# A change to a kernel

A Trainium2 kernel in raw Bass. Each change is traced through the code before it is run; then its result is given, and at the end why.

## The inputs

From the reference program:

~~~python
kernel_name = 'mk_vit_tower_d1_tok_img512_r4_bfeb8d'
~~~

The reference program's inputs, by name, type and shape:

~~~text
x: float32 [64, 1, 128, 128]
L0_tok_W1_w: float32 [128, 256]
L0_tok_W1_b: float32 [128]
L0_tok_W1_sw: float32 [128, 256]
L0_tok_W1_sb: float32 [128]
L0_tok_W2_w: float32 [128, 256]
L0_tok_W2_b: float32 [128]
L0_tok_W2_sw: float32 [128, 256]
L0_tok_W2_sb: float32 [128]
L0_tok_W3_w: float32 [128, 128]
L0_tok_W3_b: float32 [128]
L0_tok_eps_in1: float32 [256]
L0_tok_eps_out1: float32 [128]
L0_tok_eps_in2: float32 [256]
L0_tok_eps_out2: float32 [128]
L0_attn_W_qkv: float32 [128, 256]
L0_attn_W_proj: float32 [128, 128]
L0_attn_b_proj: float32 [128]
L0_ffn_expert_sel: float32 [32, 128]
L0_ffn_keys: float32 [32, 128, 128]
L0_ffn_values: float32 [32, 128, 128]
~~~

## The kernel

This version passes the check below. Parts that the changes do not touch are left out, as marked.

~~~python
from contextlib import ExitStack
import concourse.bass as bass
from concourse import mybir
F32 = mybir.dt.float32
BF16 = mybir.dt.bfloat16
I32 = mybir.dt.int32
U32 = mybir.dt.uint32
ALU = mybir.AluOpType
ACT = mybir.ActivationFunctionType
AX_X = mybir.AxisListType.X
P = 128
def vit_tower_kernel(nc, x_t, w_t, sw_t, w_cols, w3_t, bias_rows, w_qv, w_out, sel_t, keys, values,
                     pos, out):
    HALVES, _, T = x_t.shape
    SEQS, L, D = out.shape
    HID = w_t.shape[-1]
    HEADS, HD = 8, D // 8
    E = keys.shape[1]
    TILES = T // P
    GT = 4
    GROUPS = TILES // GT
    GTOK = GT * P
    GSEQ = GTOK // L
    GB = (3, 3, 2)
    BLOCKS = len(GB)
    BT = tuple(GT * n for n in GB)
    BTM = max(BT)
    LAST = tuple(sum(GB[:b + 1]) - 1 for b in range(BLOCKS))
    FIRST = tuple(GT * (LAST[b] + 1) - BT[b] for b in range(BLOCKS))
    assert LAST[-1] == GROUPS - 1
    SCH = tuple(-(-(2 * bt + E - 1) // GT) for bt in BT)
    CHUNKS = sum(SCH)
    KR = 4
    COMBINE_AT = 20
# ... lines 35 to 40 left out
    HP = 32
    VW = HD + 1
    VROW = 3 * 2 * VW + 64
    assert L == 64 and D == 128 and HID == 128 and HALVES == 2
    EPS = 1e-5
    V_BANK = (6,) * (BLOCKS - 2) + (2, 3)
    N_BANK = (5,) * (BLOCKS - 2) + (1, 5)
    ROW_BANK, HID_BANK, Y_BANK = 0, 4, 2
    def x2_at(g):
        return 0 if g == GROUPS - 1 else 1
    def bank_of(g):
        return 6 if g == GROUPS - 1 else 7
# ... lines 53 to 58 left out
    def block_of(t):
        return max(b for b in range(BLOCKS) if t >= FIRST[b])
    xg_dram = [nc.dram_tensor(f"xg_rows{b}", [SCH[b] * GTOK, D], F32, kind="Internal").ap()
               for b in range(BLOCKS)]
    y_dram = [nc.dram_tensor(f"y_rows{b}", [SCH[b] * GTOK, D], F32, kind="Internal").ap()
               for b in range(BLOCKS)]
    with ExitStack() as ctx:
        def sb(name, shape, dt=F32):
            return ctx.enter_context(nc.sbuf_tensor(name, shape, dt))
        def sem(name):
            return ctx.enter_context(nc.semaphore(name))
        banks = [ctx.enter_context(nc.psum_tensor(f"bank{i}", [P, 512], F32)) for i in range(8)]
# ... lines 71 to 74 left out
        ident = sb("ident", [P, P])
# ... lines 76 to 104 left out
        pos_u = sb("pos_u", [P, 2, TILES], U32)
        etab = sb("etab", [1, BLOCKS, P], I32)
        bmaxsq = sb("bmaxsq", [P, TILES])
        seqmax = sb("seqmax", [TILES // 2, 3, 2])
        seqmax_b = sb("seqmax_b", [TILES // 2, P])
        XS = 2 * T
        arena_a = sb("arena_a", [P, XS])
        xT = arena_a[:, :].rearrange("p (f t) -> p f t", f=2)
        bT = arena_a[:, 0:2 * 2 * GTOK].rearrange("p (u f t) -> p u f t", u=2, f=2)
        probs = arena_a[:, 2 * 2 * GTOK:2 * 2 * GTOK + 4 * GTOK].rearrange("p (r t f j) -> p r t f j", r=4, t=GT, f=2)
        arena_b = sb("arena_b", [P, 10 * 1024 + 512])
        mish = arena_b[:, 0:2 * 4 * GTOK].rearrange("p (u k t) -> p u k t", u=2, k=4)
        XR = 6
        o = 8 * GTOK
        xg = arena_a[:, o:o + XR * GTOK].rearrange("p (u t d) -> p u t d", u=XR, t=GT)
        o += XR * GTOK
        xgT = arena_a[:, o:o + 2 * GTOK].rearrange("p (u t) -> p u t", u=2)
        assert o + 2 * GTOK <= XS
        keyc = sb("keyc", [P, KR, GT, HID])
        hexT = sb("hexT", [P, 2, GTOK])
        yb = sb("yb", [P, 2, GT, D])
        o = 0
        def part(n):
            nonlocal o
            o += n
            return arena_b[:, o - n:o]
        xnT = part(2 * GTOK).rearrange("p (u t) -> p u t", u=2)
        sq = part(GTOK)
        aT = part(2 * 2 * GTOK).rearrange("p (u f t) -> p u f t", u=2, f=2)
        o_sb = part(2 * GTOK).rearrange("p (u t b j d) -> p u t b j d", u=2, t=GT, b=2, j=4)
        o = 2 * 6 * GTOK
        vbd = part(2 * GT * 2 * VROW).rearrange("p (u t b v) -> p u t b v", u=2, t=GT, b=2)
        x2T = part(2 * GTOK).rearrange("p (u t) -> p u t", u=2)
        oT = x2T
        a_tok = sb("a_tok", [P, 2, GT, HEADS, HP])
# ... lines 140 to 144 left out
        mv = sb("mv", [P, 2, GT, 2])
        veps = sb("veps", [P, 2, GT])
        rstd = sb("rstd", [P, 2, GT])
        all_mv = sb("all_mv", [P, TILES, 2])
        sel = sb("sel", [P, 2, GT, E])
        minus_w = sb("minus_w", [P, GT, 2])
        m8 = sb("m8", [P, GT, 8])
# ... lines 152 to 160 left out
        YR, OR = 8, 4
# ... lines 162 to 177 left out
        S = {n: sem(n) for n in names}
# ... lines 179 to 230 left out
        def _(pool):
# ... lines 232 to 246 left out
            pool.tensor_tensor(f_abs[:, :], f_abs[:, :], half[:, 0:6], ALU.pow).then_inc(S["s_powed"], 1)
            def ln1_rstd(n):
                pool.wait_ge(S["ln_eps"], n + 1)
                pool.tensor_tensor(rstd[:, n % 2], veps[:, n % 2], mhalf[:, :], ALU.pow).then_inc(S["ln_rstd"], 1)
            def add_bproj(n):
                pool.wait_ge(S["ln_xn"], GT * (n + 1))
                ts = slice(GT * n, GT * n + GT)
                pool.tensor_tensor(h[:, ts], h[:, ts], bias_b[:, 1].unsqueeze(1).to_broadcast([P, GT, D]), ALU.add)\
                    .then_inc(S["hb_done"], 1)
# ... lines 256 to 265 left out
                    pool.memset(vbd[r, u, :, b, 0:HEADS * VW].rearrange("p t (h v) -> p t h v", v=VW)[:, :, :, HD:VW],
                                1.0).then_inc(S["s_bg"], 1)
            pool.wait_ge(S["s_bg"], 5)
            for n in range(GROUPS):
                ln1_rstd(n)
                if n >= 1:
                    add_bproj(n - 1)
            add_bproj(GROUPS - 1)
            def scatter(b, t, k):
                pool.indirect_dma_start(
                    xg_dram[b], bass.IndirectOffsetOnAxis(ap=pos_u[:, k, t:t + 1], axis=0),
                    xn[:, t, :], None).then_inc(S[f"scat{b}"], 16)
# ... lines 278 to 287 left out
                    for t in range(at, at + BT[b] // 2):
                        for k in range(2):
                            scatter(b, t, k)
            for t in range(TILES):
                if t in FIRST:
                    n = sum(SCH[:block_of(t) + 1])
                    pool.wait_ge(S["y_st0"], 16 * -(-n // 2))
# ... lines 295 to 300 left out
        def _(act):
            def gate_in(n):
                u = n % 2
                act.wait_ge(S["lin_ps"], 2 * n + 1)
                if n >= 2:
                    act.wait_ge(S["m_gi"], n - 1)
                    act.wait_ge(S["m_min"], n - 1)
                act.activation(mish[:, u, 0], banks[2 + 2 * u][:, :], ACT.Identity, bias=bn_col[:, 0:1])\
                   .then_inc(S["m_gate"], 1)
            def gate_exp(n):
                u = n % 2
                act.wait_ge(S["m_min"], n + 1)
                act.activation(mish[:, u, 2], mish[:, u, 2], ACT.Exp).then_inc(S["m_exp"], 1)
            def gate_square(n):
                u = n % 2
                act.wait_ge(S["m_exp"], n + 1)
                act.activation(mish[:, u, 2], mish[:, u, 2], ACT.Square, bias=ones_f[:, 0:1]).then_inc(S["m_square"], 1)
            def gate_log(n):
                u = n % 2
                act.wait_ge(S["m_square"], n + 1)
                act.activation(mish[:, u, 2], mish[:, u, 2], ACT.Ln, bias=ones_f[:, 0:1]).then_inc(S["m_log"], 1)
            def gate_recip(n):
                u = n % 2
                act.wait_ge(S["m_log"], n + 1)
                act.activation(mish[:, u, 2], mish[:, u, 2], ACT.Exp, scale=-1.0).then_inc(S["m_rec"], 1)
            def ln1_apply(n):
                act.wait_ge(S["ln_shift"], n + 1)
                for t in range(GT):
                    act.activation(xn[:, GT * n + t], h[:, GT * n + t], ACT.Identity, bias=shift[:, n % 2, t:t + 1],
                                   scale=rstd[:, n % 2, t:t + 1]).then_inc(S["ln_xn"], 1)
# ... lines 331 to 334 left out
                act.activation(eo_diag[:, a], ident[:, :], ACT.Copy, scale=f_abs[:, a:a + 1]).then_inc(S["s_diag"], 1)
            act.wait_ge(S["s_ones"], 3)
            act.wait_ge(S["s_wn"], 5)
            for n in range(GROUPS + 1):
                if n < GROUPS:
                    gate_in(n)
                if n >= 1:
                    gate_log(n - 1)
                if n < GROUPS:
                    gate_exp(n)
                if n >= 1:
                    gate_recip(n - 1)
                if n < GROUPS:
                    gate_square(n)
                if n >= 3:
                    ln1_apply(n - 3)
            def e_xT(g):
                act.wait_ge(S["xT_in_psum"], g + 1)
                if g >= 2:
                    act.wait_ge(S["qv_in_psum"], GT * (g - 1))
                act.activation(xnT[:, g % 2], banks[0][:, :], ACT.Copy).then_inc(S["xT_copied"], 1)
            def qv_half(q):
                return banks[1 + q][:, :].rearrange("p (t a h d) -> p t a h d", t=2, a=2, h=HEADS)
            def e_sq(g, q):
                if g >= 1:
                    act.wait_ge(S["q_norms"], g)
                act.wait_ge(S["qv_in_psum"], GT * g + 2 * q + 2)
                act.activation(sq[:, 256 * q:256 * q + 256].rearrange("p (t x) -> p t x", t=2),
                               qv_half(q)[:, :, 0].rearrange("p t h d -> p t (h d)"), ACT.Square).then_inc(S["q_squared"], 1)
            def e_q(g, q):
                if g == 0 and q == 0:
                    act.wait_ge(S["tok_zero"], 3)
                if g >= 2:
                    act.wait_ge(S["aT_in_psum"], 2 * (g - 1))
                    act.wait_ge(S["b_rows_done"], 3 * (g - 1))
                act.activation(a_tok[:, g % 2, 2 * q:2 * q + 2, :, 0:HD], qv_half(q)[:, :, 0], ACT.Copy)\
                   .then_inc(S["q_copied"], 1)
            def e_v(g, q):
                if g == 0 and q == 0:
# ... lines 374 to 376 left out
                for b in range(2):
                    r = slice(L * b, L * b + L)
                    act.activation(
                        vbd[r, g % 2, 2 * q:2 * q + 2, b, 0:HEADS * VW]
                        .rearrange("p t (h v) -> p t h v", v=VW)[:, :, :, 0:HD],
                        qv_half(q)[r, :, 1], ACT.Copy).then_inc(S["v_copied"], 1)
            def e_a(g):
                u = g % 2
                act.wait_ge(S["norm_products"], g + 1)
                act.activation(c8[:, u, 1], c8[:, u, 0], ACT.Ln, bias=tiny[:, 0:1]).then_inc(S["root_first"], 1)
                act.wait_ge(S["root_first"], 2 * g + 1)
                act.activation(c8[:, u, 1], c8[:, u, 1], ACT.Exp, scale=0.5).then_inc(S["root_first"], 1)
# ... lines 389 to 394 left out
            def e_aT(g, f):
                act.wait_ge(S["aT_in_psum"], 2 * g + f + 1)
                if g >= 2:
                    act.wait_ge(S["scores_ready"], 2 * (g - 1))
                act.activation(aT[:, g % 2, f], banks[1 + f][:, :], ACT.Copy).then_inc(S["aT_copied"], 1)
            def e_bT(g):
                act.wait_ge(S["bT_in_psum"], 2 * g + 2)
                if g >= 2:
                    act.wait_ge(S["scores_ready"], 2 * (g - 1))
                act.activation(bT[:, g % 2, 1], banks[1][:, :], ACT.Copy).then_inc(S["bT_high_copied"], 1)
            def e_rstd2(g):
                act.wait_ge(S["ln2_eps"], g + 1)
                if g >= 2:
                    act.wait_ge(S["ln2_xn"], GT * (g - 1))
                act.activation(rstd[:, g % 2], veps[:, g % 2], ACT.Ln).then_inc(S["ln2_log"], 1)
                act.wait_ge(S["ln2_log"], g + 1)
                act.activation(rstd[:, g % 2], rstd[:, g % 2], ACT.Exp, scale=-0.5).then_inc(S["ln2_rstd"], 1)
            def e_oT(g):
                act.wait_ge(S["oT_in_psum"], g + 1)
                act.activation(oT[:, 0], banks[bank_of(g)][:, :], ACT.Copy).then_inc(S["oT_copied"], 1)
# ... lines 415 to 420 left out
                    act.wait_ge(S["sel_plus_one"], g)
                act.activation(sel[:, 0].rearrange("p t e -> p (t e)"), banks[bank_of(g)][:, 0:GT * E], ACT.Exp, scale=-1.0)\
                   .then_inc(S["sel_exp"], 1)
            act.wait_ge(S["m_u"], GROUPS - 1)
            e_xT(0)
            ln1_apply(GROUPS - 2)
            for q in range(2):
                e_sq(0, q)
            for q in range(2):
                e_q(0, q)
                e_v(0, q)
            e_a(0)
            ln1_apply(GROUPS - 1)
            e_aT(0, 0)
            e_aT(0, 1)
            e_bT(0)
            for g in range(GROUPS - 1):
                nxt, old = True, g >= 1
                if old:
                    e_oT(g - 1)
# ... lines 441 to 464 left out
                    e_sel(g - 1)
                if nxt:
                    e_bT(g + 1)
            def f_xT(n):
                act.wait_ge(S["rowsT_in_psum"], n + 1)
                if n >= 2:
                    act.wait_ge(S["hidden_ps"], n - 1)
# ... lines 472 to 488 left out
            G = GROUPS - 1
# ... lines 490 to 527 left out
        def _(dve):
# ... lines 529 to 563 left out
            def gate_min(n):
                u = n % 2
                dve.wait_ge(S["m_gate"], n + 1)
                if n >= 2:
                    dve.wait_ge(S["m_u"], n - 1)
                dve.tensor_scalar(mish[:, u, 2], mish[:, u, 0], 20.0, None, ALU.min).then_inc(S["m_min"], 1)
            def gate_inner(n):
                u = n % 2
                dve.wait_ge(S["lin_ps"], 2 * n + 2)
                if n == 0:
                    dve.wait_ge(S["s_wn"], 5)
                if n >= 2:
                    dve.wait_ge(S["m_u"], n - 1)
                dve.scalar_tensor_tensor(out=mish[:, u, 1], in0=banks[3 + 2 * u][:, :], scalar=bn_col[:, 1:2],
                                         in1=mish[:, u, 0], op0=ALU.add, op1=ALU.mult).then_inc(S["m_gi"], 1)
            def gate_out(n):
                u = n % 2
                dve.wait_ge(S["m_rec"], n + 1)
                dve.wait_ge(S["m_gi"], n + 1)
                if n >= 2:
                    dve.wait_ge(S["w3_ps"], n - 1)
                dve.scalar_tensor_tensor(out=mish[:, u, 3], in0=mish[:, u, 2], scalar=0.5, in1=mish[:, u, 1],
                                         op0=ALU.subtract, op1=ALU.mult).then_inc(S["m_u"], 1)
            def ln1_add(n):
                u = n % 2
                ts = slice(GT * n, GT * n + GT)
                if n == 0:
                    dve.wait_ge(S["s_wn"], 6)
                dve.wait_ge(S["w3_ps"], n + 1)
                dve.scalar_tensor_tensor(out=h[:, ts], in0=banks[6 + u][:, :].rearrange("p (t d) -> p t d", t=GT),
                                         scalar=-2.0, in1=base[:, :].unsqueeze(1).to_broadcast([P, GT, D]),
                                         op0=ALU.mult, op1=ALU.add).then_inc(S["h_done"], 1)
# ... lines 596 to 609 left out
            def ln1_shift(n):
                u = n % 2
                dve.wait_ge(S["ln_rstd"], n + 1)
                if n >= 2:
                    dve.wait_ge(S["ln_xn"], GT * (n - 1))
                dve.scalar_tensor_tensor(out=shift[:, u],
                                         in0=all_mv[:, GT * n:GT * n + GT, 0:1].rearrange("p t a -> p (t a)"),
                                         scalar=-1.0, in1=rstd[:, u], op0=ALU.mult, op1=ALU.mult)\
                   .then_inc(S["ln_shift"], 1)
            def seq_norms(i):
                v, ve, vr = (seqmax[:, k] for k in range(3))
                dve.wait_ge(S["n2_ps"], i + 1)
                dve.tensor_reduce(v, banks[(1, 7)[i]][0:TILES // 2, 0:P].rearrange("p (b l) -> p b l", b=2), AX_X, ALU.max)\
                   .then_inc(S["bm_s"], 1)
                dve.wait_ge(S["bm_s"], 4 * i + 1)
                dve.tensor_scalar(ve, v, EPS, None, ALU.add).then_inc(S["bm_s"], 1)
                dve.wait_ge(S["bm_s"], 4 * i + 2)
                dve.reciprocal(vr, ve).then_inc(S["bm_s"], 1)
                dve.wait_ge(S["bm_s"], 4 * i + 3)
                dve.scalar_tensor_tensor(out=seqmax_b[:, :].rearrange("p (b l) -> p b l", b=2),
                                         in0=v.unsqueeze(2).to_broadcast([TILES // 2, 2, L]), scalar=float(D),
                                         in1=vr.unsqueeze(2).to_broadcast([TILES // 2, 2, L]),
                                         op0=ALU.mult, op1=ALU.mult).then_inc(S["bm_s"], 1)
            def seq_norms_out(i):
                dve.wait_ge(S["bm_ps"], i + 1)
                dve.tensor_copy(bmaxsq[:, TILES // 2 * i:TILES // 2 * (i + 1)], banks[(1, 7)[i]][:, P:P + TILES // 2])\
                   .then_inc(S["bm_dve"], 1)
            def d_v(g):
                u = g % 2
                dve.wait_ge(S["q_squared"], 2 * g + 2)
# ... lines 640 to 645 left out
                    dve.wait_ge(S["aT_in_psum"], 2 * (g - 1))
                dve.tensor_copy(a_tok[:, u, :, :, HD:HD + 1].rearrange("p t h x -> p (t h) x"),
                                v8[:, u].unsqueeze(2)).then_inc(S["q_rows_done"], 1)
            for n in range(GROUPS + 2):
                if n < GROUPS:
                    gate_min(n)
                if 1 <= n <= GROUPS:
                    gate_inner(n - 1)
                if n >= 2:
                    ln1_add(n - 2)
                if n >= 3:
                    ln1_shift(n - 3)
                if 1 <= n <= GROUPS:
                    gate_out(n - 1)
                if n >= 2:
                    ln1_stats(n - 2)
                if n == GROUPS // 2 + 2:
                    seq_norms(0)
                if n == GROUPS // 2 + 3:
                    seq_norms_out(0)
            def d_cx(g):
                u = g % 2
                dve.wait_ge(S["seq_norm_ps"], g + 1)
                if g % (GROUPS // 2) == 0:
                    dve.wait_ge(S["bm_dve"], g // (GROUPS // 2) + 1)
                dve.tensor_tensor(c8[:, u, 0].rearrange("p (t h) -> p t h", t=GT),
                                  banks[0][:, 0:GT * HEADS].rearrange("p (t h) -> p t h", t=GT),
                                  bmaxsq[:, GT * g:GT * g + GT].unsqueeze(2).to_broadcast([P, GT, HEADS]),
                                  ALU.mult).then_inc(S["norm_products"], 1)
# ... lines 675 to 694 left out
            def d_bT(g):
                dve.wait_ge(S["bT_in_psum"], 2 * g + 1)
                if g >= 2:
                    dve.wait_ge(S["scores_ready"], 2 * (g - 1))
                dve.tensor_copy(bT[:, g % 2, 0], banks[0][:, :]).then_inc(S["bT_low_copied"], 1)
# ... lines 700 to 710 left out
            def d_ln2(g):
# ... lines 712 to 721 left out
                for t in range(GT):
                    dve.bn_aggr(mv[:, u, t, :], stats[:, t, :]).then_inc(S["ln2_mv"], 1)
                dve.wait_ge(S["ln2_mv"], GT * (g + 1))
                dve.tensor_scalar(veps[:, u], mv[:, u, :, 1:2].rearrange("p t a -> p (t a)"), EPS, None, ALU.add)\
                   .then_inc(S["ln2_eps"], 1)
            def d_ln2_apply(g):
                dve.wait_ge(S["ln2_rstd"], g + 1)
                for t in range(GT):
                    dve.tensor_scalar(xn[:, GT * g + t], h[:, GT * g + t], mv[:, g % 2, t, 0:1],
                                      rstd[:, g % 2, t:t + 1], ALU.subtract, ALU.mult).then_inc(S["ln2_xn"], 1)
            def d_top(g):
                dve.wait_ge(S["sel_exp"], g + 1)
                dve.tensor_scalar(sel[:, 1], sel[:, 0], -1.0, 1.0, ALU.mult, ALU.subtract).then_inc(S["sel_plus_one"], 1)
# ... lines 735 to 782 left out
            def key_copy(n):
# ... lines 784 to 790 left out
                    skip_runtime_bounds_check_because="1 to E of the E experts begin at or before a unit, and d_etab takes one off")
                for t, e in enumerate(experts):
                    dve.tensor_copy(keyc[:, n % KR, t:t + 1, :], keys_sb[:, bass.ds(e, 1), :]).then_inc(S["keys_copied"], 1)
            d_v(0)
            d_cx(0)
            ln1_shift(GROUPS - 1)
            d_cc(0)
            d_bT(0)
            for g in range(GROUPS - 1):
                nxt, old = True, g >= 1
                if g - 2 in LAST:
                    b = LAST.index(g - 2)
# ... lines 803 to 808 left out
                    d_ln2(g - 1)
                if nxt:
                    d_v(g + 1)
                if old:
                    d_ln2_apply(g - 1)
                if nxt:
                    d_cx(g + 1)
                d_o(g, 0)
                if nxt:
                    d_cc(g + 1)
                d_o(g, 1)
                if nxt:
                    d_bT(g + 1)
                if old:
                    d_top(g - 1)
                if g == 0:
                    seq_norms(1)
                    seq_norms_out(1)
            def combine(t):
                g = t // GT
                dve.wait_ge(S[f"gat{t % YR}"], 32 * (t // YR + 1))
# ... lines 830 to 836 left out
            G = GROUPS - 1
# ... lines 838 to 862 left out
        def _(pe):
            def linear(n):
                u = n % 2
                pe.wait_ge(S[f"ld_x{n}"], 16)
                for a in range(2):
                    if n >= 2:
                        pe.wait_ge(S["m_gate" if a == 0 else "m_gi"], n - 1)
                    for f in range(2):
                        mm = pe.matmul(banks[2 + 2 * u + a][:, :], wn_t[:, a, f, :],
                                       xT[:, f, GTOK * n:GTOK * n + GTOK], start=(f == 0), stop=(f == 1))
                    mm.then_inc(S["lin_ps"], 1)
            def embed(n):
                u = n % 2
                pe.wait_ge(S["m_u"], n + 1)
                if n >= 2:
                    pe.wait_ge(S["h_done"], n - 1)
                for t in range(GT):
                    mm = pe.matmul(banks[6 + u][:, D * t:D * t + D], mish[:, u, 3, P * t:P * t + P], w3T[:, :],
                                   start=True, stop=True)
                mm.then_inc(S["w3_ps"], 1)
# ... lines 883 to 895 left out
            def t_qv(g):
                pe.wait_ge(S["xT_copied"], g + 1)
                pe.wait_ge(S["ld_attn"], 16 * 4)
                if g >= 1:
                    pe.wait_ge(S["bT_high_copied"], g)
                    pe.wait_ge(S["aT_copied"], 2 * g)
                for t in range(GT):
                    pe.matmul(banks[1 + t // 2][:, 256 * (t % 2):256 * (t % 2) + 256], xnT[:, g % 2, P * t:P * t + P],
                              wqv[:, :], start=True, stop=True)\
                      .then_inc(S["qv_in_psum"], 1)
            def t_a2(g):
                pe.wait_ge(S["q_norms"], g + 1)
                pe.wait_ge(S["xT_copied"], g + 1)
                pe.matmul(banks[0][:, 0:GT * HEADS], seq_ones[:, :], v8[:, g % 2], start=True, stop=True)\
                  .then_inc(S["seq_norm_ps"], 1)
            def t_at(g, f):
                pe.wait_ge(S["q_rows_done"], g + 1)
                pe.wait_ge(S["q_copied"], 2 * (g + 1))
                pe.wait_ge(S["v_copied"], GT * g + 2 * f + 2)
                for t in range(GT):
                    mm = pe.transpose(banks[1 + f][:, P * t:P * t + P],
                                      a_tok[:, g % 2, t, 4 * f:4 * f + 4, :].rearrange("p h x -> p (h x)"),
                                      ident[:, :])
                mm.then_inc(S["aT_in_psum"], 1)
            def t_bt(g, f):
                pe.wait_ge(S["b_rows_done"], 3 * (g + 1))
                pe.wait_ge(S["aT_copied"], 2 * g + 1)
                for t in range(GT):
                    mm = pe.transpose(banks[f][:, P * t:P * t + P],
                                      b_tok[:, g % 2, t, 4 * f:4 * f + 4, :].rearrange("p h x -> p (h x)"),
                                      ident[:, :])
                mm.then_inc(S["bT_in_psum"], 1)
            def t_s(g, p):
                if p == 0:
                    pe.wait_ge(S["bT_low_copied"], g + 1)
                    pe.wait_ge(S["bT_high_copied"], g + 1)
                    pe.wait_ge(S["aT_copied"], 2 * (g + 1))
# ... lines 933 to 959 left out
                mm.then_inc(S["heads_in_psum"], 1)
            def t_ot(g):
                if g == 0:
                    pe.wait_ge(S["bm_dve"], 2)
                pe.wait_ge(S["heads_done"], 2 * (g + 1))
                if g == GROUPS - 1:
                    pe.wait_ge(S["probs_ready"], 4 * GROUPS)
# ... lines 967 to 1027 left out
                pe.matmul(n_ps[0:1, P:2 * P], ecol[:, 0:1], ident[:, :], start=True, stop=True)\
                  .then_inc(S["tile_expert_ps"], 1)
            def t_n2(i):
                pe.wait_ge(S["ln_mv"], TILES // 2 * (i + 1))
                pe.transpose(banks[(1, 7)[i]][0:TILES // 2, 0:P],
                             all_mv[:, TILES // 2 * i:TILES // 2 * (i + 1), 1:2].rearrange("p t a -> p (t a)"), ident[:, :])\
                  .then_inc(S["n2_ps"], 1)
            def t_bm(i):
                pe.wait_ge(S["bm_s"], 4 * (i + 1))
                pe.transpose(banks[(1, 7)[i]][:, P:P + TILES // 2], seqmax_b[:, :], ident[0:TILES // 2, 0:TILES // 2])\
                  .then_inc(S["bm_ps"], 1)
            for n in range(GROUPS + 2):
                if n < GROUPS:
                    linear(n)
                if n >= 2:
                    embed(n - 2)
                if n == GROUPS // 2 + 2:
                    t_n2(0)
                if n == GROUPS // 2 + 3:
                    t_bm(0)
                if n == GROUPS:
                    t_x(0)
            pe.wait_ge(S["m_gate"], GROUPS - 1)
            pe.wait_ge(S["bm_dve"], 1)
            t_qv(0)
            t_a2(0)
            t_at(0, 0)
            t_at(0, 1)
            t_bt(0, 0)
            t_bt(0, 1)
            for g in range(GROUPS - 1):
                nxt, old = True, g >= 1
                if old:
                    t_ot(g - 1)
# ... lines 1062 to 1064 left out
                    t_count(LAST.index(g - 2))
                    t_before(LAST.index(g - 2))
                t_s(g, 0)
                if g - 2 in LAST:
                    t_first(LAST.index(g - 2))
                    t_row(LAST.index(g - 2))
                if old:
                    t_y(g - 1)
                if nxt:
                    t_qv(g + 1)
                t_s(g, 1)
                if g == 0:
                    t_n2(1)
                t_o(g, 0)
                if nxt:
                    t_a2(g + 1)
                    t_at(g + 1, 0)
                if old:
                    t_x2(g - 1)
                t_o(g, 1)
                if nxt:
                    t_at(g + 1, 1)
                if old:
                    t_l(g - 1)
                if nxt:
                    t_bt(g + 1, 0)
                    t_bt(g + 1, 1)
                if g == 0:
                    t_bm(1)
            def f_tp(n):
                pe.wait_ge(S[f"xg_l{n % XR}"], 16 * (n // XR + 1))
                if n == 0:
# ... lines 1097 to 1131 left out
            G = GROUPS - 1
# ... lines 1133 to 1173 left out
def kernel(**inputs):
# ... lines 1175 to 1178 left out
    seqs, _, high, wide = a["x"].shape
# ... lines 1180 to 1211 left out
    args = [nc.dram_tensor(k, v.shape, mybir.dt.from_np(v.dtype), kind="ExternalInput").ap()
            for k, v in arrays.items()]
    args.append(nc.dram_tensor("tokens_out", (seqs, tokens, emb), F32, kind="ExternalOutput").ap())
# ... lines 1215 to 1218 left out
~~~

## The check

Each version is built for the chip and then run in the instruction-level simulator with its race detector on. The run must end, and the outputs must be finite and agree with the reference within bounds. A version can fail by a data race, a semaphore race, a deadlock, NaN or inf, wrong values, a read of memory that it has not written, or a refusal by the build. The simulator fills memory that was never written with NaN and refuses most reads of bytes that still belong to an earlier tile. The race detector takes semaphore waits and drains, with what follows from them, as order. Queue order serves between TensorE's matmuls and transposes, except in the row-tile case below; on another engine it does not order a compute instruction's write after an earlier compute instruction's read, whatever the distance. It also counts as data races, when nothing orders them, two engines on one PSUM bank and 32-partition quadrant, reads included; two matmuls from different row tiles of one tiling mode into one bank and quadrant; and two Pool instructions in which different Q7 cores both read or both write the same 16 partitions, the cores being counted from each operand's start partition. A wait on an engine's compute instruction covers its earlier compute instructions. Most reads of SBUF or PSUM bytes last written under another tensor's name are refused, padding included.

## Change 1, to the kernel above

~~~diff
--- before.py
+++ after.py
@@ -43,9 +43,13 @@
     VROW = 3 * 2 * VW + 64
     assert L == 64 and D == 128 and HID == 128 and HALVES == 2
     EPS = 1e-5
+    NORMS = ((0, 8, 1, 0), (8, 12, 7, 0), (20, 12, 0, P))
+    NORM_GROUPS = tuple(first // GT for first, _, _, _ in NORMS)
     V_BANK = (6,) * (BLOCKS - 2) + (2, 3)
     N_BANK = (5,) * (BLOCKS - 2) + (1, 5)
     ROW_BANK, HID_BANK, Y_BANK = 0, 4, 2
+    def qv_bank(g, q):
+        return (1, 0 if g == 0 else 2)[q]
     def x2_at(g):
         return 0 if g == GROUPS - 1 else 1
     def bank_of(g):
@@ -105,14 +109,14 @@
         pos_u = sb("pos_u", [P, 2, TILES], U32)
         etab = sb("etab", [1, BLOCKS, P], I32)
         bmaxsq = sb("bmaxsq", [P, TILES])
-        seqmax = sb("seqmax", [TILES // 2, 3, 2])
-        seqmax_b = sb("seqmax_b", [TILES // 2, P])
+        seqmax = sb("seqmax", [12, 3, 2])
+        seqmax_b = sb("seqmax_b", [12, P])
         XS = 2 * T
         arena_a = sb("arena_a", [P, XS])
         xT = arena_a[:, :].rearrange("p (f t) -> p f t", f=2)
         bT = arena_a[:, 0:2 * 2 * GTOK].rearrange("p (u f t) -> p u f t", u=2, f=2)
         probs = arena_a[:, 2 * 2 * GTOK:2 * 2 * GTOK + 4 * GTOK].rearrange("p (r t f j) -> p r t f j", r=4, t=GT, f=2)
-        arena_b = sb("arena_b", [P, 10 * 1024 + 512])
+        arena_b = sb("arena_b", [P, 25 * GTOK + 96])
         mish = arena_b[:, 0:2 * 4 * GTOK].rearrange("p (u k t) -> p u k t", u=2, k=4)
         XR = 6
         o = 8 * GTOK
@@ -120,10 +124,13 @@
         o += XR * GTOK
         xgT = arena_a[:, o:o + 2 * GTOK].rearrange("p (u t) -> p u t", u=2)
         assert o + 2 * GTOK <= XS
-        keyc = sb("keyc", [P, KR, GT, HID])
-        hexT = sb("hexT", [P, 2, GTOK])
-        yb = sb("yb", [P, 2, GT, D])
-        o = 0
+        keyc = arena_b[:, 0:KR * GTOK].rearrange("p (u t d) -> p u t d", u=KR, t=GT)
+        o = KR * GTOK
+        hexT = arena_b[:, o:o + 2 * GTOK].rearrange("p (u t) -> p u t", u=2)
+        o += 2 * GTOK
+        yb = arena_b[:, o:o + 2 * GTOK].rearrange("p (u t d) -> p u t d", u=2, t=GT)
+        o += 2 * GTOK
+        assert o == 2 * 4 * GTOK
         def part(n):
             nonlocal o
             o += n
@@ -132,7 +139,6 @@
         sq = part(GTOK)
         aT = part(2 * 2 * GTOK).rearrange("p (u f t) -> p u f t", u=2, f=2)
         o_sb = part(2 * GTOK).rearrange("p (u t b j d) -> p u t b j d", u=2, t=GT, b=2, j=4)
-        o = 2 * 6 * GTOK
         vbd = part(2 * GT * 2 * VROW).rearrange("p (u t b v) -> p u t b v", u=2, t=GT, b=2)
         x2T = part(2 * GTOK).rearrange("p (u t) -> p u t", u=2)
         oT = x2T
@@ -145,6 +151,8 @@
         mv = sb("mv", [P, 2, GT, 2])
         veps = sb("veps", [P, 2, GT])
         rstd = sb("rstd", [P, 2, GT])
+        veps2 = sb("veps2", [P, 2, GT])
+        rstd2 = sb("rstd2", [P, 2, GT])
         all_mv = sb("all_mv", [P, TILES, 2])
         sel = sb("sel", [P, 2, GT, E])
         minus_w = sb("minus_w", [P, GT, 2])
@@ -247,6 +255,8 @@
             pool.tensor_tensor(f_abs[:, :], f_abs[:, :], half[:, 0:6], ALU.pow).then_inc(S["s_powed"], 1)
             def ln1_rstd(n):
                 pool.wait_ge(S["ln_eps"], n + 1)
+                if n >= 2:
+                    pool.wait_ge(S["ln_xn"], GT * (n - 1))
                 pool.tensor_tensor(rstd[:, n % 2], veps[:, n % 2], mhalf[:, :], ALU.pow).then_inc(S["ln_rstd"], 1)
             def add_bproj(n):
                 pool.wait_ge(S["ln_xn"], GT * (n + 1))
@@ -266,11 +276,14 @@
                     pool.memset(vbd[r, u, :, b, 0:HEADS * VW].rearrange("p t (h v) -> p t h v", v=VW)[:, :, :, HD:VW],
                                 1.0).then_inc(S["s_bg"], 1)
             pool.wait_ge(S["s_bg"], 5)
-            for n in range(GROUPS):
+            for n in range(5):
                 ln1_rstd(n)
-                if n >= 1:
+                if 1 <= n <= 3:
                     add_bproj(n - 1)
-            add_bproj(GROUPS - 1)
+            for n in range(5, GROUPS):
+                ln1_rstd(n)
+                add_bproj(n - 2)
+            add_bproj(GROUPS - 2)
             def scatter(b, t, k):
                 pool.indirect_dma_start(
                     xg_dram[b], bass.IndirectOffsetOnAxis(ap=pos_u[:, k, t:t + 1], axis=0),
@@ -288,6 +301,8 @@
                     for t in range(at, at + BT[b] // 2):
                         for k in range(2):
                             scatter(b, t, k)
+                if b == 0:
+                    add_bproj(GROUPS - 1)
             for t in range(TILES):
                 if t in FIRST:
                     n = sum(SCH[:block_of(t) + 1])
@@ -335,39 +350,26 @@
                 act.activation(eo_diag[:, a], ident[:, :], ACT.Copy, scale=f_abs[:, a:a + 1]).then_inc(S["s_diag"], 1)
             act.wait_ge(S["s_ones"], 3)
             act.wait_ge(S["s_wn"], 5)
-            for n in range(GROUPS + 1):
-                if n < GROUPS:
-                    gate_in(n)
-                if n >= 1:
-                    gate_log(n - 1)
-                if n < GROUPS:
-                    gate_exp(n)
-                if n >= 1:
-                    gate_recip(n - 1)
-                if n < GROUPS:
-                    gate_square(n)
-                if n >= 3:
-                    ln1_apply(n - 3)
             def e_xT(g):
                 act.wait_ge(S["xT_in_psum"], g + 1)
                 if g >= 2:
                     act.wait_ge(S["qv_in_psum"], GT * (g - 1))
                 act.activation(xnT[:, g % 2], banks[0][:, :], ACT.Copy).then_inc(S["xT_copied"], 1)
-            def qv_half(q):
-                return banks[1 + q][:, :].rearrange("p (t a h d) -> p t a h d", t=2, a=2, h=HEADS)
+            def qv_half(g, q):
+                return banks[qv_bank(g, q)][:, :].rearrange("p (t a h d) -> p t a h d", t=2, a=2, h=HEADS)
             def e_sq(g, q):
                 if g >= 1:
                     act.wait_ge(S["q_norms"], g)
                 act.wait_ge(S["qv_in_psum"], GT * g + 2 * q + 2)
                 act.activation(sq[:, 256 * q:256 * q + 256].rearrange("p (t x) -> p t x", t=2),
-                               qv_half(q)[:, :, 0].rearrange("p t h d -> p t (h d)"), ACT.Square).then_inc(S["q_squared"], 1)
+                               qv_half(g, q)[:, :, 0].rearrange("p t h d -> p t (h d)"), ACT.Square).then_inc(S["q_squared"], 1)
             def e_q(g, q):
                 if g == 0 and q == 0:
                     act.wait_ge(S["tok_zero"], 3)
                 if g >= 2:
                     act.wait_ge(S["aT_in_psum"], 2 * (g - 1))
                     act.wait_ge(S["b_rows_done"], 3 * (g - 1))
-                act.activation(a_tok[:, g % 2, 2 * q:2 * q + 2, :, 0:HD], qv_half(q)[:, :, 0], ACT.Copy)\
+                act.activation(a_tok[:, g % 2, 2 * q:2 * q + 2, :, 0:HD], qv_half(g, q)[:, :, 0], ACT.Copy)\
                    .then_inc(S["q_copied"], 1)
             def e_v(g, q):
                 if g == 0 and q == 0:
@@ -379,7 +381,7 @@
                     act.activation(
                         vbd[r, g % 2, 2 * q:2 * q + 2, b, 0:HEADS * VW]
                         .rearrange("p t (h v) -> p t h v", v=VW)[:, :, :, 0:HD],
-                        qv_half(q)[r, :, 1], ACT.Copy).then_inc(S["v_copied"], 1)
+                        qv_half(g, q)[r, :, 1], ACT.Copy).then_inc(S["v_copied"], 1)
             def e_a(g):
                 u = g % 2
                 act.wait_ge(S["norm_products"], g + 1)
@@ -406,9 +408,9 @@
                 act.wait_ge(S["ln2_eps"], g + 1)
                 if g >= 2:
                     act.wait_ge(S["ln2_xn"], GT * (g - 1))
-                act.activation(rstd[:, g % 2], veps[:, g % 2], ACT.Ln).then_inc(S["ln2_log"], 1)
+                act.activation(rstd2[:, g % 2], veps2[:, g % 2], ACT.Ln).then_inc(S["ln2_log"], 1)
                 act.wait_ge(S["ln2_log"], g + 1)
-                act.activation(rstd[:, g % 2], rstd[:, g % 2], ACT.Exp, scale=-0.5).then_inc(S["ln2_rstd"], 1)
+                act.activation(rstd2[:, g % 2], rstd2[:, g % 2], ACT.Exp, scale=-0.5).then_inc(S["ln2_rstd"], 1)
             def e_oT(g):
                 act.wait_ge(S["oT_in_psum"], g + 1)
                 act.activation(oT[:, 0], banks[bank_of(g)][:, :], ACT.Copy).then_inc(S["oT_copied"], 1)
@@ -421,19 +423,35 @@
                     act.wait_ge(S["sel_plus_one"], g)
                 act.activation(sel[:, 0].rearrange("p t e -> p (t e)"), banks[bank_of(g)][:, 0:GT * E], ACT.Exp, scale=-1.0)\
                    .then_inc(S["sel_exp"], 1)
-            act.wait_ge(S["m_u"], GROUPS - 1)
-            e_xT(0)
-            ln1_apply(GROUPS - 2)
-            for q in range(2):
-                e_sq(0, q)
-            for q in range(2):
-                e_q(0, q)
-                e_v(0, q)
+            for n in range(GROUPS - 1):
+                gate_in(n)
+                if n >= 1:
+                    gate_log(n - 1)
+                gate_exp(n)
+                if n >= 1:
+                    gate_recip(n - 1)
+                gate_square(n)
+                if 3 <= n <= 5:
+                    ln1_apply(n - 3)
+                if n == 5:
+                    e_xT(0)
+            e_sq(0, 0)
+            e_sq(0, 1)
+            e_q(0, 0)
+            e_q(0, 1)
+            gate_in(GROUPS - 1)
+            e_v(0, 0)
+            gate_log(GROUPS - 2)
+            e_v(0, 1)
+            gate_exp(GROUPS - 1)
+            gate_recip(GROUPS - 2)
             e_a(0)
-            ln1_apply(GROUPS - 1)
+            gate_square(GROUPS - 1)
             e_aT(0, 0)
             e_aT(0, 1)
+            gate_log(GROUPS - 1)
             e_bT(0)
+            gate_recip(GROUPS - 1)
             for g in range(GROUPS - 1):
                 nxt, old = True, g >= 1
                 if old:
@@ -465,6 +483,8 @@
                     e_sel(g - 1)
                 if nxt:
                     e_bT(g + 1)
+                if g + 3 < GROUPS:
+                    ln1_apply(g + 3)
             def f_xT(n):
                 act.wait_ge(S["rowsT_in_psum"], n + 1)
                 if n >= 2:
@@ -617,23 +637,24 @@
                                          scalar=-1.0, in1=rstd[:, u], op0=ALU.mult, op1=ALU.mult)\
                    .then_inc(S["ln_shift"], 1)
             def seq_norms(i):
-                v, ve, vr = (seqmax[:, k] for k in range(3))
+                first, n, bank, c = NORMS[i]
+                v, ve, vr = (seqmax[0:n, k] for k in range(3))
                 dve.wait_ge(S["n2_ps"], i + 1)
-                dve.tensor_reduce(v, banks[(1, 7)[i]][0:TILES // 2, 0:P].rearrange("p (b l) -> p b l", b=2), AX_X, ALU.max)\
+                dve.tensor_reduce(v, banks[bank][0:n, c:c + P].rearrange("p (b l) -> p b l", b=2), AX_X, ALU.max)\
                    .then_inc(S["bm_s"], 1)
                 dve.wait_ge(S["bm_s"], 4 * i + 1)
                 dve.tensor_scalar(ve, v, EPS, None, ALU.add).then_inc(S["bm_s"], 1)
                 dve.wait_ge(S["bm_s"], 4 * i + 2)
                 dve.reciprocal(vr, ve).then_inc(S["bm_s"], 1)
                 dve.wait_ge(S["bm_s"], 4 * i + 3)
-                dve.scalar_tensor_tensor(out=seqmax_b[:, :].rearrange("p (b l) -> p b l", b=2),
-                                         in0=v.unsqueeze(2).to_broadcast([TILES // 2, 2, L]), scalar=float(D),
-                                         in1=vr.unsqueeze(2).to_broadcast([TILES // 2, 2, L]),
+                dve.scalar_tensor_tensor(out=seqmax_b[0:n, :].rearrange("p (b l) -> p b l", b=2),
+                                         in0=v.unsqueeze(2).to_broadcast([n, 2, L]), scalar=float(D),
+                                         in1=vr.unsqueeze(2).to_broadcast([n, 2, L]),
                                          op0=ALU.mult, op1=ALU.mult).then_inc(S["bm_s"], 1)
             def seq_norms_out(i):
+                first, n, bank, c = NORMS[i]
                 dve.wait_ge(S["bm_ps"], i + 1)
-                dve.tensor_copy(bmaxsq[:, TILES // 2 * i:TILES // 2 * (i + 1)], banks[(1, 7)[i]][:, P:P + TILES // 2])\
-                   .then_inc(S["bm_dve"], 1)
+                dve.tensor_copy(bmaxsq[:, first:first + n], banks[bank][:, c + P:c + P + n]).then_inc(S["bm_dve"], 1)
             def d_v(g):
                 u = g % 2
                 dve.wait_ge(S["q_squared"], 2 * g + 2)
@@ -646,28 +667,11 @@
                     dve.wait_ge(S["aT_in_psum"], 2 * (g - 1))
                 dve.tensor_copy(a_tok[:, u, :, :, HD:HD + 1].rearrange("p t h x -> p (t h) x"),
                                 v8[:, u].unsqueeze(2)).then_inc(S["q_rows_done"], 1)
-            for n in range(GROUPS + 2):
-                if n < GROUPS:
-                    gate_min(n)
-                if 1 <= n <= GROUPS:
-                    gate_inner(n - 1)
-                if n >= 2:
-                    ln1_add(n - 2)
-                if n >= 3:
-                    ln1_shift(n - 3)
-                if 1 <= n <= GROUPS:
-                    gate_out(n - 1)
-                if n >= 2:
-                    ln1_stats(n - 2)
-                if n == GROUPS // 2 + 2:
-                    seq_norms(0)
-                if n == GROUPS // 2 + 3:
-                    seq_norms_out(0)
             def d_cx(g):
                 u = g % 2
                 dve.wait_ge(S["seq_norm_ps"], g + 1)
-                if g % (GROUPS // 2) == 0:
-                    dve.wait_ge(S["bm_dve"], g // (GROUPS // 2) + 1)
+                if g in NORM_GROUPS:
+                    dve.wait_ge(S["bm_dve"], NORM_GROUPS.index(g) + 1)
                 dve.tensor_tensor(c8[:, u, 0].rearrange("p (t h) -> p t h", t=GT),
                                   banks[0][:, 0:GT * HEADS].rearrange("p (t h) -> p t h", t=GT),
                                   bmaxsq[:, GT * g:GT * g + GT].unsqueeze(2).to_broadcast([P, GT, HEADS]),
@@ -722,13 +726,13 @@
                 for t in range(GT):
                     dve.bn_aggr(mv[:, u, t, :], stats[:, t, :]).then_inc(S["ln2_mv"], 1)
                 dve.wait_ge(S["ln2_mv"], GT * (g + 1))
-                dve.tensor_scalar(veps[:, u], mv[:, u, :, 1:2].rearrange("p t a -> p (t a)"), EPS, None, ALU.add)\
+                dve.tensor_scalar(veps2[:, u], mv[:, u, :, 1:2].rearrange("p t a -> p (t a)"), EPS, None, ALU.add)\
                    .then_inc(S["ln2_eps"], 1)
             def d_ln2_apply(g):
                 dve.wait_ge(S["ln2_rstd"], g + 1)
                 for t in range(GT):
                     dve.tensor_scalar(xn[:, GT * g + t], h[:, GT * g + t], mv[:, g % 2, t, 0:1],
-                                      rstd[:, g % 2, t:t + 1], ALU.subtract, ALU.mult).then_inc(S["ln2_xn"], 1)
+                                      rstd2[:, g % 2, t:t + 1], ALU.subtract, ALU.mult).then_inc(S["ln2_xn"], 1)
             def d_top(g):
                 dve.wait_ge(S["sel_exp"], g + 1)
                 dve.tensor_scalar(sel[:, 1], sel[:, 0], -1.0, 1.0, ALU.mult, ALU.subtract).then_inc(S["sel_plus_one"], 1)
@@ -791,11 +795,36 @@
                     skip_runtime_bounds_check_because="1 to E of the E experts begin at or before a unit, and d_etab takes one off")
                 for t, e in enumerate(experts):
                     dve.tensor_copy(keyc[:, n % KR, t:t + 1, :], keys_sb[:, bass.ds(e, 1), :]).then_inc(S["keys_copied"], 1)
+            for n in range(GROUPS - 1):
+                gate_min(n)
+                if n >= 1:
+                    gate_inner(n - 1)
+                if n >= 2:
+                    ln1_add(n - 2)
+                if n >= 3:
+                    ln1_shift(n - 3)
+                if n >= 1:
+                    gate_out(n - 1)
+                if n >= 2:
+                    ln1_stats(n - 2)
+                if n == 4:
+                    seq_norms(0)
+                if n == 5:
+                    seq_norms_out(0)
+            gate_inner(GROUPS - 2)
             d_v(0)
+            gate_min(GROUPS - 1)
+            ln1_add(GROUPS - 3)
             d_cx(0)
-            ln1_shift(GROUPS - 1)
+            gate_inner(GROUPS - 1)
             d_cc(0)
+            gate_out(GROUPS - 2)
             d_bT(0)
+            seq_norms(1)
+            gate_out(GROUPS - 1)
+            ln1_add(GROUPS - 2)
+            seq_norms_out(1)
+            ln1_shift(4)
             for g in range(GROUPS - 1):
                 nxt, old = True, g >= 1
                 if g - 2 in LAST:
@@ -809,21 +838,31 @@
                     d_ln2(g - 1)
                 if nxt:
                     d_v(g + 1)
+                if g == 0:
+                    ln1_add(GROUPS - 1)
+                if 1 <= g <= 3:
+                    ln1_shift(g + 4)
                 if old:
                     d_ln2_apply(g - 1)
                 if nxt:
                     d_cx(g + 1)
+                if g == 3:
+                    seq_norms(2)
                 d_o(g, 0)
+                if g == 3:
+                    seq_norms_out(2)
                 if nxt:
                     d_cc(g + 1)
                 d_o(g, 1)
+                if g == 1:
+                    ln1_stats(GROUPS - 1)
                 if nxt:
                     d_bT(g + 1)
+                if g == 0:
+                    ln1_stats(GROUPS - 3)
+                    ln1_stats(GROUPS - 2)
                 if old:
                     d_top(g - 1)
-                if g == 0:
-                    seq_norms(1)
-                    seq_norms_out(1)
             def combine(t):
                 g = t // GT
                 dve.wait_ge(S[f"gat{t % YR}"], 32 * (t // YR + 1))
@@ -876,6 +915,8 @@
                 pe.wait_ge(S["m_u"], n + 1)
                 if n >= 2:
                     pe.wait_ge(S["h_done"], n - 1)
+                if n == GROUPS - 1:
+                    pe.wait_ge(S["bm_dve"], 2)
                 for t in range(GT):
                     mm = pe.matmul(banks[6 + u][:, D * t:D * t + D], mish[:, u, 3, P * t:P * t + P], w3T[:, :],
                                    start=True, stop=True)
@@ -896,22 +937,29 @@
             def t_qv(g):
                 pe.wait_ge(S["xT_copied"], g + 1)
                 pe.wait_ge(S["ld_attn"], 16 * 4)
+                if g == 0:
+                    pe.wait_ge(S["bm_dve"], 1)
                 if g >= 1:
                     pe.wait_ge(S["bT_high_copied"], g)
                     pe.wait_ge(S["aT_copied"], 2 * g)
                 for t in range(GT):
-                    pe.matmul(banks[1 + t // 2][:, 256 * (t % 2):256 * (t % 2) + 256], xnT[:, g % 2, P * t:P * t + P],
+                    pe.matmul(banks[qv_bank(g, t // 2)][:, 256 * (t % 2):256 * (t % 2) + 256], xnT[:, g % 2, P * t:P * t + P],
                               wqv[:, :], start=True, stop=True)\
                       .then_inc(S["qv_in_psum"], 1)
             def t_a2(g):
                 pe.wait_ge(S["q_norms"], g + 1)
                 pe.wait_ge(S["xT_copied"], g + 1)
+                if g == 0:
+                    pe.wait_ge(S["q_copied"], 2)
+                    pe.wait_ge(S["v_copied"], GT)
                 pe.matmul(banks[0][:, 0:GT * HEADS], seq_ones[:, :], v8[:, g % 2], start=True, stop=True)\
                   .then_inc(S["seq_norm_ps"], 1)
             def t_at(g, f):
                 pe.wait_ge(S["q_rows_done"], g + 1)
                 pe.wait_ge(S["q_copied"], 2 * (g + 1))
                 pe.wait_ge(S["v_copied"], GT * g + 2 * f + 2)
+                if g == 0 and f == 1:
+                    pe.wait_ge(S["m_gate"], GROUPS - 1)
                 for t in range(GT):
                     mm = pe.transpose(banks[1 + f][:, P * t:P * t + P],
                                       a_tok[:, g % 2, t, 4 * f:4 * f + 4, :].rearrange("p h x -> p (h x)"),
@@ -920,12 +968,20 @@
             def t_bt(g, f):
                 pe.wait_ge(S["b_rows_done"], 3 * (g + 1))
                 pe.wait_ge(S["aT_copied"], 2 * g + 1)
+                if g == 4:
+                    pe.wait_ge(S["bm_dve"], 3)
                 for t in range(GT):
                     mm = pe.transpose(banks[f][:, P * t:P * t + P],
                                       b_tok[:, g % 2, t, 4 * f:4 * f + 4, :].rearrange("p h x -> p (h x)"),
                                       ident[:, :])
                 mm.then_inc(S["bT_in_psum"], 1)
             def t_s(g, p):
+                if g == 0:
+                    pe.wait_ge(S["m_gi"], GROUPS - 1 + p)
+                    if p == 0:
+                        pe.wait_ge(S["m_gate"], GROUPS)
+                    else:
+                        pe.wait_ge(S["h_done"], GROUPS - 1)
                 if p == 0:
                     pe.wait_ge(S["bT_low_copied"], g + 1)
                     pe.wait_ge(S["bT_high_copied"], g + 1)
@@ -960,7 +1016,7 @@
                 mm.then_inc(S["heads_in_psum"], 1)
             def t_ot(g):
                 if g == 0:
-                    pe.wait_ge(S["bm_dve"], 2)
+                    pe.wait_ge(S["h_done"], GROUPS)
                 pe.wait_ge(S["heads_done"], 2 * (g + 1))
                 if g == GROUPS - 1:
                     pe.wait_ge(S["probs_ready"], 4 * GROUPS)
@@ -1028,33 +1084,38 @@
                 pe.matmul(n_ps[0:1, P:2 * P], ecol[:, 0:1], ident[:, :], start=True, stop=True)\
                   .then_inc(S["tile_expert_ps"], 1)
             def t_n2(i):
-                pe.wait_ge(S["ln_mv"], TILES // 2 * (i + 1))
-                pe.transpose(banks[(1, 7)[i]][0:TILES // 2, 0:P],
-                             all_mv[:, TILES // 2 * i:TILES // 2 * (i + 1), 1:2].rearrange("p t a -> p (t a)"), ident[:, :])\
+                first, n, bank, c = NORMS[i]
+                pe.wait_ge(S["ln_mv"], first + n)
+                if i == 1:
+                    pe.wait_ge(S["h_done"], GROUPS - 2)
+                pe.transpose(banks[bank][0:n, c:c + P],
+                             all_mv[:, first:first + n, 1:2].rearrange("p t a -> p (t a)"), ident[:, :])\
                   .then_inc(S["n2_ps"], 1)
             def t_bm(i):
+                first, n, bank, c = NORMS[i]
                 pe.wait_ge(S["bm_s"], 4 * (i + 1))
-                pe.transpose(banks[(1, 7)[i]][:, P:P + TILES // 2], seqmax_b[:, :], ident[0:TILES // 2, 0:TILES // 2])\
+                pe.transpose(banks[bank][:, c + P:c + P + n], seqmax_b[0:n, :], ident[0:n, 0:n])\
                   .then_inc(S["bm_ps"], 1)
-            for n in range(GROUPS + 2):
-                if n < GROUPS:
-                    linear(n)
+            for n in range(GROUPS - 1):
+                linear(n)
                 if n >= 2:
                     embed(n - 2)
-                if n == GROUPS // 2 + 2:
+                if n == 4:
                     t_n2(0)
-                if n == GROUPS // 2 + 3:
+                if n == 5:
                     t_bm(0)
-                if n == GROUPS:
                     t_x(0)
-            pe.wait_ge(S["m_gate"], GROUPS - 1)
-            pe.wait_ge(S["bm_dve"], 1)
-            t_qv(0)
+                if n == 6:
+                    t_qv(0)
+            linear(GROUPS - 1)
+            embed(GROUPS - 3)
             t_a2(0)
             t_at(0, 0)
             t_at(0, 1)
+            t_n2(1)
             t_bt(0, 0)
             t_bt(0, 1)
+            embed(GROUPS - 2)
             for g in range(GROUPS - 1):
                 nxt, old = True, g >= 1
                 if old:
@@ -1065,6 +1126,8 @@
                     t_count(LAST.index(g - 2))
                     t_before(LAST.index(g - 2))
                 t_s(g, 0)
+                if g == 0:
+                    t_bm(1)
                 if g - 2 in LAST:
                     t_first(LAST.index(g - 2))
                     t_row(LAST.index(g - 2))
@@ -1072,13 +1135,17 @@
                     t_y(g - 1)
                 if nxt:
                     t_qv(g + 1)
+                if g == 0:
+                    embed(GROUPS - 1)
                 t_s(g, 1)
-                if g == 0:
-                    t_n2(1)
                 t_o(g, 0)
                 if nxt:
                     t_a2(g + 1)
+                    if g == 3:
+                        t_n2(2)
                     t_at(g + 1, 0)
+                    if g == 3:
+                        t_bm(2)
                 if old:
                     t_x2(g - 1)
                 t_o(g, 1)
@@ -1089,8 +1156,6 @@
                 if nxt:
                     t_bt(g + 1, 0)
                     t_bt(g + 1, 1)
-                if g == 0:
-                    t_bm(1)
             def f_tp(n):
                 pe.wait_ge(S[f"xg_l{n % XR}"], 16 * (n // XR + 1))
                 if n == 0:
~~~

### Trace

**Step 1. The diff in order.** Here GROUPS = 8, GT = 4, TILES = 32, GTOK = 512, LAST = (2, 5, 7).
- NORMS: three chunks, (first, n, bank, column): (0, 8, bank 1, 0), (8, 12, bank 7, 0), (20, 12, bank 0, 128). NORM_GROUPS = (0, 2, 5).
- `qv_bank`: q = 1 goes to bank 0 for g = 0, else bank 2.
- `seqmax`, `seqmax_b`: 12 rows. `arena_b`: 12896 columns. `keyc`, `hexT`, `yb` overlay `mish`; `xnT` and later parts start at 4096.
- `veps2`, `rstd2`: new, for the second norm.
- Pool: `ln1_rstd` gains an `ln_xn` wait; `add_bproj` calls move later.
- ACT, DVE, PE: the gate pipeline's tail is interleaved with group 0 of attention. Norm chunk 2 runs at g = 3.
- PE waits added in `embed`, `t_qv`, `t_a2`, `t_at`, `t_bt`, `t_s`, `t_ot`, `t_n2`.

**Step 2. Arena layout.** `keyc` is 0..2047, `hexT` ..3071, `yb` ..4095, so the assert holds. Then `xnT` 4096..5119, `sq` ..5631, `aT` ..7679, `o_sb` ..8703. VROW = 166, so `vbd` takes 2656 columns, to 11359, and `x2T` ends at 12383. That leaves 512 columns for any part in the unseen lines. The three overlaid tensors leave their own allocations (4096 columns) while the arena grows by 2144, so SBUF use falls.

Does a late `keyc` write race with `mish`? The last `mish` reader is `embed(7)`. `ln1_add(7)` waits `w3_ps` >= 8, and that `embed` waited `m_u` >= 8, so DVE is past every gate access. `key_copy` is partly unseen, but routing of block 0 comes only at g = 4.

**Step 3. `xnT` early.** `e_xT(0)` runs at ACT n = 5. It writes 4096..4607, clear of `mish`, so dropping `act.wait_ge(S["m_u"], GROUPS - 1)` costs nothing there. `bT` and `probs` overlay `xT` in `arena_a`. `linear(7)` is ahead of `t_bt(0,0)` and `t_s(0,0)` on PE, and the copies into `bT` and `probs` follow those matmuls' semaphores.

**Step 4. `rstd` and `shift`.** Pool `ln1_rstd(4)` overwrites slot 0 after `ln_xn` >= 12, which is `ln1_apply(2)` complete. That apply waited `ln_shift` >= 3, so both readers are done. At n = 5 the wait is 16 (`ln1_apply(3)`, end of ACT g = 0); at n = 7 it is 24 (end of g = 2). `ln1_shift(7)` at DVE g = 3 needs `ln_rstd` 8, available by then. The second norm no longer shares these tiles; `d_ln2_apply` waits `ln2_rstd` before `veps2` is reused.

**Step 5. Could the prologue deadlock?**
- PE n = 4: `t_n2(0)` needs `ln_mv` 8, from `ln1_stats(1)` at DVE n = 3.
- PE n = 5: `t_bm(0)` needs `bm_s` 4, from DVE n = 4.
- PE n = 6: `t_qv(0)` needs `xT_copied` 1 and `bm_dve` 1, both from n = 5.
- `linear(7)` needs `m_gi` 6, from DVE n = 6. `gate_in(7)` then supplies `gate_min(7)`.
- `t_a2(0)` needs `v_copied` 4; ACT reaches `e_v(0,1)` after `gate_log(6)`, which needs only ACT's own square.
- `gate_out(7)` needs `gate_recip(7)`, behind `e_bT(0)`, which needs `t_bt(0,1)`; `d_cc(0)` precedes on DVE.
- `seq_norms_out(1)` needs `t_bm(1)`, behind `t_s(0,0)`, which needs `m_gi` 7 and `m_gate` 8, both already issued.

No cycle appears among the printed waits.

**Step 6. Prologue banks.** Group 0's q = 1 half is in bank 0. `t_a2(0)` overwrites it after `q_copied` 2 and `v_copied` 4, so ACT's reads are complete. `t_at(0,1)` enters bank 2 after `m_gate` 7, the read by `gate_in(6)`. `t_n2(1)` enters bank 7 after `h_done` 6, the read by `ln1_add(5)`. `embed(7)` returns to bank 7 only at `bm_dve` 2. `t_ot(0)` waits `h_done` 8. The banks `t_s` writes are not printed; its new waits are satisfiable.

**Step 7. Chunk 1's scratch.** `seq_norms(1)` rewrites `seqmax` and `seqmax_b` on DVE. `seq_norms_out(0)` had waited `bm_ps` 1, and PE issued that transpose after `bm_s` 4, so the old reads are finished. `bmaxsq` for tiles 8..19 is first needed by `d_cx(2)`, which waits `bm_dve` 2.

**Step 8. Chunk 2 in bank 0 at g = 3.** PE runs, in order, `t_a2(4)`, `t_n2(2)`, `t_at(4, 0)`, `t_bm(2)`. `t_a2(4)` writes `banks[0][:, 0:GT * HEADS]`, all 128 partitions of columns 0..31, and increments `seq_norm_ps` to 5. DVE runs `d_cx(4)`: `dve.wait_ge(S["seq_norm_ps"], g + 1)`, then reads `banks[0][:, 0:GT * HEADS]`.

`t_n2(2)` has `first, n, bank, c` = 20, 12, 0, 128. It transposes into `banks[0][0:12, 128:256]`: same bank, quadrant 0, different columns. Is it held until `d_cx(4)` has read? Its first wait is `ln_mv` >= 32, met by `ln1_stats(7)` at DVE g = 1, two trips earlier. Its only other wait stands under `if i == 1:` and is skipped. Nothing between `t_a2(4)` and `t_n2(2)` on PE mentions `norm_products`, `b_rows_done` or any signal later than `d_cx(4)`; the waits in `t_a2(4)` itself concern `q_norms` and `xT_copied`, which come before that read.

So PE's transpose write and DVE's read of bank 0, quadrant 0 follow the same `t_a2(4)` and have no edge between them.

**Step 9. Do disjoint columns excuse it?** No. The Trainium skill's PSUM page states that two different engines on one bank × 32-partition quadrant collide even at disjoint columns, and that guarding must be by bank × quadrant, not by address. The check counts this pair as a data race, reads included.

**Step 10. The rest of chunk 2.** `t_bm(2)` waits `bm_s` 12, and DVE's `seq_norms(2)` comes after `d_cx(4)`, so that one is ordered. `t_bt(4,0)` waits `bm_dve` 3 before rewriting bank 0. `d_cx(5)` waits `bm_dve` 3 for tiles 20..31. Only `t_n2(2)` is unguarded.

**Step 11. Weighing.** Layout, scratch reuse and the prologue's waits hold as far as printed. The one fault is `t_n2(2)` writing bank 0, quadrant 0 beside the read in `d_cx(4)`, unordered on every schedule. The forecast is a data race reported as a PSUM bank conflict at g = 3.

Verdict before the run: it fails with a data race (chance of passing: 6 in 100).

### Result

The version failed with a data race.

~~~text
PsumBankConflict: PSUM bank conflict (core 0): DVE READ(bank0) and the earlier PE WRITE(bank0) both use PSUM bank 0, partitions 0-31, and nothing orders them: the earlier instruction is PE instruction #623 and engine DVE is only synchronized with PE instructions through #622.
Prior Instruction I-5078 :  PE Matmult wait:S[ln_mv]>=32 out=[dt.float32@bank0_set+128:[[512, 12], [1, 128]]] in=[dt.float32@ident_set:[[128, 128], [1, 128]], dt.float32@all_mv_set+41:[[64, 128], [2, 12]]] start_tensor_calc=True stop_tensor_calc=True is_transpose=True tile_size=(128, 32) tile_position=(0, 0)  update:S[n2_ps]++1
Current Instruction I-2194 : DVE TensorTensor wait:S[seq_norm_ps]>=5 out=[dt.float32@c8_set:[[192, 128], [1, 32]]] in=[dt.float32@bank0_set:[[512, 128], [1, 32]], dt.float32@bmaxsq_set+16:[[32, 128], [1, 4], [0, 8]]] op=AluOpType.mult  update:S[norm_products]++1
~~~

## Trying a fix

Step 8 found this fault: PE instruction #623, with `ln_mv`>=32 and output `bank0_set+128`, is `t_n2(2)`. The DVE multiply waiting for `seq_norm_ps`>=5 is `d_cx(4)`, ordered only through #622, `t_a2(4)`. The transpose must wait for that read, which raises `norm_products` to 5.

~~~diff
--- before.py
+++ after.py
@@ -1089,4 +1089,6 @@
                 if i == 1:
                     pe.wait_ge(S["h_done"], GROUPS - 2)
+                elif i == 2:
+                    pe.wait_ge(S["norm_products"], NORM_GROUPS[i])
                 pe.transpose(banks[bank][0:n, c:c + P],
                              all_mv[:, first:first + n, 1:2].rearrange("p t a -> p (t a)"), ident[:, :])\
~~~

`NORM_GROUPS[2]` is 5, so `t_n2(2)` starts only after `d_cx(4)` has read bank 0. That read needs `t_a2(4)`, which PE has already issued, and no printed DVE wait before it needs `t_n2(2)`, so no cycle appears. The sixth increment needs `t_a2(5)`, later on PE, so the count is safe. The trips after g = 3, with the moved `add_bproj` calls and the arena overlays, rest partly on left-out lines and may hide another fault. Chance of passing: 83 in 100.

The patched version passed the check.

The pass confirms that waiting for five `norm_products` increments cures the race in the simulator; the patched version was not run on a chip. The arena overlay and interleaved prologue stay. On PE, `t_at(4, 0)`, issued after `t_n2(2)`, now also stands behind `d_cx(4)`. The pass also answers the forecast's doubt about left-out lines, for this check.

## Why change 1 failed

The Trainium skill's PSUM page gives the deciding rule: two engines are kept apart per bank and 32-partition quadrant, so disjoint columns do not help. Before the change, the norm transposes used banks 1 and 7, away from the bank that `d_cx` reads. On a chip, an actual overlap risks `PSUM_COLLISION` and wrong read data; that was not run here.

The trace in hindsight. The forecast was right. Step 8 decided it by asking whether any wait on PE followed the reader's completion, rather than only the write's own input. Step 9 closed the disjoint-column excuse.

Step 6 left the banks of `t_s` open, and step 2 rested partly on the unseen body of `key_copy`. The patched version keeps the arena overlay and the interleaved prologue, so its pass settles those doubts for the simulator.

To carry over. When a change puts accesses of two engines, reads included, into one PSUM bank and quadrant, check that waits order each such pair, one way or the other, directly or through other waits. A wait on the new write's own input orders it after the other access only where that input follows that access, as `bm_s` 12 does for `t_bm(2)` and `ln_mv` 32 does not for `t_n2(2)`. Disjoint columns do not excuse an unordered pair.
